# A change to a kernel

A Trainium2 kernel in raw Bass. Each change is traced through the code before it is run; then its result is given, and at the end why.

## The inputs

The reference program's inputs, by name, type and shape:

~~~text
L0_attn_x: float32 [4, 1024, 256]
L0_attn_w_attn: float32 [256, 768]
L0_attn_w_proj: float32 [256, 256]
L0_ffn_wqkv: float32 [2, 256, 1536]
L0_ffn_q_scale: float32 [2, 64]
L0_ffn_k_scale: float32 [2, 64]
L0_ffn_wo: float32 [2, 512, 256]
L0_ffn_ln_g: float32 [2, 256]
L0_ffn_ln_b: float32 [2, 256]
L0_ffn_w1: float32 [2, 256, 1364]
L0_ffn_b1: float32 [2, 1364]
L0_ffn_w2: float32 [2, 682, 256]
L0_ffn_b2: float32 [2, 256]
L1_attn_Wq: float32 [256, 256]
L1_attn_bq: float32 [256]
L1_attn_Wk: float32 [256, 256]
L1_attn_bk: float32 [256]
L1_attn_Wv: float32 [256, 256]
L1_attn_bv: float32 [256]
L1_attn_Wu: float32 [256, 256]
L1_attn_bu: float32 [256]
L1_attn_Wo: float32 [256, 256]
L1_attn_bo: float32 [256]
L1_attn_ln_w: float32 [256]
L1_attn_ln_b: float32 [256]
L1_ffn_W1: float32 [1024, 256]
L1_ffn_b1: float32 [1024]
L1_ffn_W2: float32 [256, 1024]
L1_ffn_b2: float32 [256]
~~~

## The kernel

This version passes the check below. Parts that the changes do not touch are left out, as marked.

~~~python
from contextlib import ExitStack
import numpy as np
import concourse.bass as bass
from concourse import mybir
F32 = mybir.dt.float32
F32R = mybir.dt.float32r
BF16 = mybir.dt.bfloat16
ALU = mybir.AluOpType
ACT = mybir.ActivationFunctionType
AX = mybir.AxisListType
P = 128
B, N, D = 4, 1024, 256
TB = N // P
NT = B * TB
KD = D // P
DEPTH = 2
NRUN = 2 * DEPTH
HEADS, DH = 8, 64
INNER = HEADS * DH
KI = INNER // P
HID = D * 4 * 2 // 3
CH = -(-HID // P)
HTAIL = HID - (CH - 1) * P
TAILG = 64
U = 4
NIT = NT // U
GRP = NIT
SCALE = 8.0
BIG = -3.0e38
H0, D0 = 16, 16
VA = D0 + 1
# ... lines 32 to 37 stand in the diff
def shape_constants():
    f = np.float32
# ... lines 40 to 44 left out
    base = (half + f(0.4 * DH)) / f(1.4 * DH)
    power = (t - f(N // 2)) / f(64.0)
    sc = np.power(base[None, :], power[:, None]).astype(f)
# ... lines 48 to 69 left out
def build(nc, a, out):
    ctx = ExitStack()
    with ctx:
        scope = [ctx]
        def sb(name, shape, dt=F32):
            return scope[-1].enter_context(nc.sbuf_tensor(name, shape, dt))
        def sem(name):
            return ctx.enter_context(nc.semaphore(name))
# ... lines 78 to 81 left out
        bank = [ctx.enter_context(nc.psum_tensor(f"bank{i}", [P, 512], F32)) for i in range(8)]
        X = sb("X", [P, NT, D])
# ... lines 84 to 98 left out
        brow = sb("brow", [P, D])
        vec = sb("vec", [P, 32])
        bias1 = sb("bias1", [P, 2 * CH + 4])
# ... lines 102 to 108 left out
        s_prepA, s_prepB, s_prepV, s_prepP = sem("prepA"), sem("prepB"), sem("prepV"), sem("prepP")
# ... lines 110 to 122 left out
        V = [sb(f"V{i}", [P, INNER]) for i in range(U)]
# ... lines 124 to 127 left out
        rs = sb("rsum", [P, HEADS])
        OTh, OTl = sb("OT_hi", [P, INNER], F32R), sb("OT_lo", [P, INNER], F32R)
# ... lines 130 to 141 stand in the diff
        scope.pop().close()
        scope.append(ExitStack())
# ... lines 144 to 161 left out
        dn = sb("den", [P, H0])
        y0 = sb("y0", [P, D])
# ... lines 164 to 170 stand in the diff
            return x[:, KD * D * i:KD * D * (i + n)].rearrange("p (k n) -> p k n", k=KD)
        wkv, wqg, wug, wog = (gate_weight(raw, i, n) for i, n in ((0, 2), (2, 1), (3, 1), (4, 1)))
# ... lines 173 to 191 left out
        s_ld = [sem(f"s_ld{i}") for i in range(U)]
        s_st = [sem(f"s_st{i}") for i in range(U)]
        s_stb = sem("s_stb")
        s_x = [sem(f"s_x{i}") for i in range(2)]
        s_passed = ctx.enter_context(nc.semaphore("s_passed"))
        s_peHT, s_acHT, s_dvHT, s_peV, s_acV, s_plRN = sem("s_peHT"), sem("s_acHT"), sem("s_dvHT"), sem("s_peV"), sem("s_acV"), sem("s_plRN")
        s_peQK, s_acSQ, s_dvRT, s_dvSS, s_plAD, s_dvQN, s_peKT, s_acKT, s_dvKT = ([sem(f"{x}{j}") for j in "qk"] for x in ("s_peQK", "s_acSQ", "s_dvRT", "s_dvSS", "s_plAD", "s_dvQN", "s_peKT", "s_acKT", "s_dvKT"))
        s_peS, s_dvMX, s_acEX, s_plPN, s_pePT, s_acPT = ([sem(f"{x}{g}") for g in range(NG)] for x in ("s_peS", "s_dvMX", "s_acEX", "s_plPN", "s_pePT", "s_acPT"))
        s_pePV, s_dvRS = ([sem(f"{x}{h}") for h in range(2)] for x in ("s_pePV", "s_dvRS"))
# ... lines 201 to 207 stand in the diff
        z_acV, z_peTQ, z_acTQ, z_peAT, z_dvAT, z_peNU = sem("z_acV"), sem("z_peTQ"), sem("z_acTQ"), sem("z_peAT"), sem("z_dvAT"), sem("z_peNU")
        z_peDL, z_acSC, z_acCY, z_dvDN, z_dvRC, z_dvY = sem("z_peDL"), sem("z_acSC"), sem("z_acCY"), sem("z_dvDN"), sem("z_dvRC"), sem("z_dvY")
        z_peTY, z_acTY, z_dvTY, z_pePR, z_dvX, z_plMG = sem("z_peTY"), sem("z_acTY"), sem("z_dvTY"), sem("z_pePR"), sem("z_dvX"), sem("z_plMG")
        z_dvYS, z_dvYA, z_plYR, z_dvYN = sem("z_dvYS"), sem("z_dvYA"), sem("z_plYR"), sem("z_dvYN")
        z_peTK, z_acTK, z_peYB = sem("z_peTK"), sem("z_acTK"), sem("z_peYB")
        s_acHH = sem("s_acHH")
        g_peKV, g_dvKV, g_acK, g_peKK, g_dvC, g_peQ = sem("g_peKV"), sem("g_dvKV"), sem("g_acK"), sem("g_peKK"), sem("g_dvC"), sem("g_peQ")
        g_acQ, g_peO, g_dvS2, g_dvA2, g_acO, g_plR2 = sem("g_acQ"), sem("g_peO"), sem("g_dvS2"), sem("g_dvA2"), sem("g_acO"), sem("g_plR2")
        g_peU, g_dvO, g_plO, g_dvU = sem("g_peU"), sem("g_dvO"), sem("g_plO"), sem("g_dvU")
        g_plBO = sem("g_plBO")
        everything = [s_raw, s_raw2, s_small, s_prepA, s_prepB, s_prepV, s_prepP, s_stb, *s_x, *s_ld, *s_st,
# ... lines 219 to 225 stand in the diff
                      z_dvYS, z_dvYA, z_plYR, z_dvYN, z_peTK, z_acTK, z_peYB, g_peKV, g_dvKV,
                      g_acK, g_peKK, g_dvC, g_peQ, g_acQ, g_peO, g_dvS2, g_dvA2, g_acO, g_plR2, g_peU, g_dvO, g_plO,
                      g_dvU, g_plBO]
        def tensor_program(e):
            prep = {'raw': 0, 'raw2': 0, 'small': 0, 'A': 0, 'B': 0, 'V': 0, 'P': 0}
            def inside(T):
                return not isinstance(T, int) or 0 <= T < NT
            def loop(n, body):
                with e.Fori(0, n) as i:
                    body(i)
            def three(o, lh, ll, rh, rl, start, stop):
                e.matmul(o, lh, rh, start=start, stop=False)
                e.matmul(o, lh, rl, start=False, stop=False)
                return e.matmul(o, ll, rh, start=False, stop=stop)
# ... lines 240 to 273 left out
            def pass_A(run):
# ... lines 275 to 282 left out
                def proj(o, u, c0, n):
                    for k in range(KD):
                        w = (slice(None), k, slice(c0, c0 + n))
                        lt = slice(k * P, (k + 1) * P)
# ... lines 287 to 363 left out
                def wo_(T, u):
# ... lines 365 to 367 left out
                    for c in range(KI):
                        lt = slice(c * P, (c + 1) * P)
# ... lines 370 to 445 left out
            def prep_F():
# ... lines 447 to 455 left out
                for c in range(CF):
# ... lines 457 to 459 left out
                for k in range(KD):
                    for c in range(CF):
                        e.transpose(bank[4 + c // 2][:, (2 * (c % 2) + k) * P:(2 * (c % 2) + k + 1) * P], Wb[:, k * FF + c * P:k * FF + (c + 1) * P], identf).then_inc(s_prepP, 1)
                        prep['P'] += 1
# ... lines 464 to 475 stand in the diff
                    e.wait_ge(s_dvXN, U * G + U + OFF)
                    e.wait_ge(s_dvLO, 2 * G + OFF)
                    for k in range(KD):
# ... lines 479 to 494 stand in the diff
                    tail = l0 and c == CH - 1
                    if c == 0:
# ... lines 497 to 538 stand in the diff
                if l0:
                    prep_w2()
                    e.wait_ge(s_prepA, prep['A'] + OFF)
# ... lines 542 to 550 stand in the diff
            def loads_lin():
                prep['raw'] += 32
            def linear_attention():
# ... lines 554 to 557 left out
                e.wait_ge(s_prepB, prep['B'] + OFF)
# ... lines 559 to 568 left out
                def proj(o, th, tl, wh, wl, c0, n):
                    for k in range(KD):
                        lt, c = (slice(k * P, (k + 1) * P), slice(c0, c0 + n))
# ... lines 572 to 683 left out
            def gated_attention():
# ... lines 685 to 691 left out
                def tr(b, t):
                    T = TB * b + t
                    e.wait_ge(z_dvXN, NT + T + 1 + OFF)
                    e.wait_ge(z_dvHT, NT + T + OFF)
                    e.wait_ge(z_dvTY, NT + TB * b + OFF)
                    for k in range(KD):
                        i = e.transpose(bank[0][:, k * P:(k + 1) * P], Xn1[t % 2][:, k * P:(k + 1) * P], identf)
                    i.then_inc(z_peTR, 1)
# ... lines 700 to 756 left out
                def pr(b, t):
# ... lines 758 to 763 left out
                    for k in range(KD):
                        lt = slice(k * P, (k + 1) * P)
# ... lines 766 to 810 left out
        def scalar_program(e):
# ... lines 812 to 814 left out
            def loop(n, body):
                with e.Fori(0, n) as i:
                    body(i)
# ... lines 818 to 854 left out
            def pass_A(run):
# ... lines 856 to 870 left out
                def tr_(T, u, j):
                    r = u % 2
                    hi = qTh[r][:, :] if j == 0 else kTh[:, :, r, :]
# ... lines 874 to 976 left out
            def prep_F():
                Wa, Wb = (raw[:, 0:CF * D], raw2[:, 0:2048])
# ... lines 979 to 985 left out
                for c in range(CF):
                    for k in range(KD):
                        prep['P'] += 1
                for k in range(KD):
                    for c in range(CF):
                        prep['P'] += 1
# ... lines 992 to 1049 stand in the diff
            def loads_lin():
                prep['raw'] += 32
            def linear_attention():
                e.wait_ge(s_raw, prep['raw'] + OFF)
                e.activation(flat(wa_h[:, :, :]), flat(wa), ACT.Copy).then_inc(s_prepA, 1)
                e.activation(flat(wp_h[:, :, :]), flat(wp), ACT.Copy).then_inc(s_prepA, 1)
# ... lines 1056 to 1058 left out
                e.wait_ge(s_prepB, prep['B'] + OFF)
# ... lines 1060 to 1128 left out
            def gated_attention():
# ... lines 1130 to 1135 left out
                def tr(b, t):
                    T = TB * b + t
                    e.wait_ge(z_peTR, NT + T + 1 + OFF)
                    e.activation(h1h[:, :, t * P:(t + 1) * P], bank[0][:, 0:D].rearrange('p (k x) -> p k x', k=KD), ACT.Copy).then_inc(z_acHT, 1)
# ... lines 1140 to 1199 left out
        def vector_program(e):
# ... lines 1201 to 1203 left out
            def loop(n, body):
                with e.Fori(0, n) as i:
                    body(i)
# ... lines 1207 to 1226 left out
            def ln_pass():
# ... lines 1228 to 1243 left out
                def two(i, last):
# ... lines 1245 to 1259 left out
            def prep_A():
# ... lines 1261 to 1265 left out
                for w in sections:
                    prep['A'] += 1
                    e.wait_ge(s_prepA, prep['A'] + OFF)
                    e.tensor_tensor(wq_l[:, :, w], raw3[:, :, w], wq_h[:, :, w].bitcast(F32), ALU.subtract).then_inc(s_prepV, 1)
# ... lines 1270 to 1272 left out
                e.tensor_tensor(flat(wo_l[:, :, :]), raw2[:, 0:KI * D], flat(wo_h[:, :, :]).bitcast(F32), ALU.subtract).then_inc(s_prepV, 1)
# ... lines 1274 to 1279 left out
                e.wait_ge(s_prepV, prep['V'] + OFF)
# ... lines 1281 to 1292 stand in the diff
                for u in range(U):
                    i = e.bn_aggr(mv[:, u, :], st[:, u, :])
                i.then_inc(s_dvAG, 1)
            def pass_A(run):
                R0 = NT * run
                def ht(T, u):
                    e.wait_ge(s_acHT, R0 + T + 1 + OFF)
                    e.tensor_tensor(hTl[u % 2][:, :], bank[1][:, 0:D], hTh[u % 2][:, :].bitcast(F32), ALU.subtract).then_inc(s_dvHT, 1)
# ... lines 1301 to 1330 left out
                def tr_(T, u, j):
                    r = u % 2
                    hi = qTh[r][:, :] if j == 0 else kTh[:, :, r, :]
                    lo = qTl[r][:, :] if j == 0 else kTl[:, :, r, :]
# ... lines 1335 to 1355 left out
                def extra(it, u):
                    last = isinstance(it, int) and it == NIT - 1
# ... lines 1358 to 1464 left out
            def prep_F():
# ... lines 1466 to 1474 left out
                for c in range(CF):
                    for k in range(KD):
                        prep['P'] += 1
                for k in range(KD):
                    for c in range(CF):
                        prep['P'] += 1
                e.wait_ge(s_prepP, prep['P'] + OFF)
                for c in range(CF):
                    src = bank[c // 2][:, 2 * (c % 2) * P:2 * (c % 2) * P + D]
                    e.tensor_copy(w1_h[:, :, c * P:(c + 1) * P], src.rearrange('p (k f) -> p k f', k=KD)).then_inc(s_prepV, 1)
                    prep['V'] += 1
# ... lines 1486 to 1492 stand in the diff
                e.wait_ge(s_prepP, prep['P'] + OFF)
            def ffn(pas, cb, l0, final=False, next_loads=None):
                nch = CH if l0 else CF
                G0 = GRP * pas
                R = Y if l0 else X
                def norm_rows(n):
                    G = G0 + n
                    e.wait_ge(s_plRV, 2 * G + 2 + OFF)
# ... lines 1501 to 1583 stand in the diff
            def merge():
                def body(n):
                    v, w = (X[:, bass.ds(U * n, U), :], Y[:, bass.ds(U * n, U), :])
                    e.scalar_tensor_tensor(flat(v), flat(w), 0.5, flat(v), ALU.mult, ALU.add).then_inc(s_mdvY, 1)
                loop(GRP, body)
                e.wait_ge(s_mdvY, GRP + OFF)
            def loads_lin():
                prep['raw'] += 32
            def linear_attention():
                e.wait_ge(s_raw, prep['raw'] + OFF)
                e.wait_ge(s_prepA, prep['A'] + 2 + OFF)
                e.tensor_tensor(flat(wa_l[:, :, :]), flat(wa), flat(wa_h[:, :, :]).bitcast(F32), ALU.subtract).then_inc(s_prepV, 1)
                e.tensor_tensor(flat(wp_l[:, :, :]), flat(wp), flat(wp_h[:, :, :]).bitcast(F32), ALU.subtract).then_inc(s_prepV, 1)
# ... lines 1597 to 1720 left out
            def gated_attention():
# ... lines 1722 to 1744 left out
                def tr(b, t):
                    T = TB * b + t
                    e.wait_ge(z_acHT, NT + T + 1 + OFF)
                    e.tensor_tensor(h1l[:, :, t * P:(t + 1) * P], bank[0][:, 0:D].rearrange('p (k x) -> p k x', k=KD), h1h[:, :, t * P:(t + 1) * P].bitcast(F32), ALU.subtract).then_inc(z_dvHT, 1)
# ... lines 1749 to 1861 left out
        def gpsimd_program(e):
# ... lines 1863 to 1865 left out
            def loop(n, body):
                with e.Fori(0, n) as i:
                    body(i)
# ... lines 1869 to 1879 left out
            def ln_pass():
# ... lines 1881 to 1885 left out
                def two(i, last):
# ... lines 1887 to 1932 left out
            def ffn_stats(pas, l0, n):
                G = GRP * pas + n
                e.wait_ge(s_dvAG, G + 1 + OFF)
                e.tensor_tensor(rv[:, :], mv[:, :, 1], eps[:, 0:U], ALU.add).then_inc(s_plRV, 1)
                e.wait_ge(s_plRV, 2 * G + 1 + OFF)
                e.tensor_tensor(rv[:, :], rv[:, :], mhalf[:, 0:U], ALU.pow).then_inc(s_plRV, 1)
            def pass_A(run):
# ... lines 1940 to 1956 left out
                def pn_(T, u, gi):
                    G = R0 + T
                    e.wait_ge(s_dvRS[gi // 2], G + 1 + OFF)
                    pair = Pb[gi][:, :].rearrange('p (h k) -> p h k', h=2)
# ... lines 1961 to 1966 left out
                def extra(it, u):
                    last = isinstance(it, int) and it == NIT - 1
# ... lines 1969 to 2007 left out
            def prep_w1():
# ... lines 2009 to 2011 left out
                pieces = [(main, HID, main), (0, 0, main), (2 * main, main, HTAIL), (2 * main + TAILG, HID + main, HTAIL)]
                prep['V'] += 2
                for i, (d0, s0, n) in enumerate(pieces):
# ... lines 2015 to 2021 stand in the diff
            def ternary(W):
# ... lines 2023 to 2029 left out
            def prep_F():
                Wa, Wb = (raw[:, 0:CF * D], raw2[:, 0:2048])
# ... lines 2032 to 2038 left out
                for c in range(CF):
                    for k in range(KD):
                        prep['P'] += 1
                for k in range(KD):
                    for c in range(CF):
                        prep['P'] += 1
# ... lines 2045 to 2069 stand in the diff
                    next_loads()
                group(0, False)
                loop(GRP - 2, lambda i: group(i + 1, False))
                group(GRP - 1, True)
                e.wait_ge(s_dvYB, U * (G0 + GRP) + OFF)
            def merge():
                e.wait_ge(s_mdvY, GRP + OFF)
            def loads_lin():
                prep['raw'] += 32
            def linear_attention():
                e.wait_ge(s_raw, prep['raw'] + OFF)
                for i in range(2):
                    e.memset(qkp[i][:, :, :, :], 0.0).then_inc(s_prepB, 1)
                    e.memset(va[i][:, :, D0:VA], 1.0).then_inc(s_prepB, 1)
                    e.memset(va[i][:, :, VA:32], 0.0).then_inc(s_prepB, 1)
# ... lines 2085 to 2194 left out
        def sync_program(e):
# ... lines 2196 to 2198 left out
            def loop(n, body):
                with e.Fori(0, n) as i:
                    body(i)
# ... lines 2202 to 2217 left out
            def ln_pass():
# ... lines 2219 to 2223 left out
                def two(i, last):
# ... lines 2225 to 2267 left out
            def ffn_load(pas, n):
                e.wait_ge(s_dvXN, U * (GRP * pas + n) + OFF)
                T = U * n
                e.dma_start(HB[:, :, 0:P], Y[:, bass.ds(T, U), 0:P]).then_inc(s_sHB, 16)
                src = yb[bass.ds(P * T + n // 2, U * P), :].rearrange('(u p) c -> p u c', p=P)
                e.dma_start(HB[:, :, P:D], src).then_inc(s_sHB, 16)
            def pass_A(run):
                def extra(it, u):
                    last = isinstance(it, int) and it == NIT - 1
# ... lines 2277 to 2343 left out
            def prep_F():
                Wa, Wb = (raw[:, 0:CF * D], raw2[:, 0:2048])
                e.dma_start(bias1[:, 0:CF], a['L1_ffn_b1'].rearrange('(c p) -> p c', p=P), allow_slow_non_contiguous=True).then_inc(s_small, 16)
                prep['small'] += 16
                e.dma_start(brow[:, :], a['L1_ffn_b2'].rearrange('(a n) -> a n', a=1).to_broadcast([P, D])).then_inc(s_small, 16)
# ... lines 2349 to 2352 left out
                for c in range(CF):
                    for k in range(KD):
                        prep['P'] += 1
                for k in range(KD):
                    for c in range(CF):
                        prep['P'] += 1
# ... lines 2359 to 2365 stand in the diff
            def ffn(pas, cb, l0, final=False, next_loads=None):
                G0 = GRP * pas
                def w2_(n):
                    G = G0 + n
                    if l0 or final:
                        e.wait_ge(s_dvYB, U * G + U + OFF)
                        T = U * n
                        if l0:
                            dst = ya[bass.ds(P * T + n // 2 + 1, U * P), :].rearrange('(u p) c -> p u c', p=P)
                            e.dma_start(dst, Y[:, bass.ds(T, U), P:D]).then_inc(s_stb, 16)
                        else:
                            e.dma_start(out_v[:, bass.ds(T, U), :], X[:, bass.ds(T, U), :]).then_inc(s_stb, 16)
                def group(n, last):
                    if l0 and (not last):
                        ffn_load(pas, n + 1)
                    w2_(n)
                if l0:
                    ffn_load(pas, 1)
                    prep_w1()
                    prep_w2()
                    e.wait_ge(s_prepA, prep['A'] + OFF)
                    e.wait_ge(s_prepV, prep['V'] + OFF)
                    e.wait_ge(s_prepB, prep['B'] + OFF)
                    next_loads()
                w2_(0)
                loop(GRP - 2, lambda i: group(i + 1, False))
                group(GRP - 1, True)
                e.wait_ge(s_dvYB, U * (G0 + GRP) + OFF)
                if l0:
                    e.wait_ge(s_stb, 16 * (G0 + GRP) + OFF)
                if final:
                    e.wait_ge(s_stb, 16 * GRP * (NRUN + 1) + OFF)
            def merge():
                e.wait_ge(s_mdvY, GRP + OFF)
# ... lines 2400 to 2404 left out
            def linear_attention():
# ... lines 2406 to 2408 left out
                e.wait_ge(s_prepB, prep['B'] + OFF)
# ... lines 2410 to 2509 left out
~~~

## The check

Each version is built for the chip and then run in the instruction-level simulator with its race detector on. The run must end, and the outputs must be finite and agree with the reference within bounds. A version can fail by a data race, a semaphore race, a deadlock, NaN or inf, wrong values, a read of memory that it has not written, or a refusal by the build. The simulator fills memory that was never written with NaN and refuses most reads of bytes that still belong to an earlier tile.

## Change 1, to the kernel above

~~~diff
--- before.py
+++ after.py
@@ -32,6 +32,8 @@
 FF = 1024
 CF = FF // P
 HALF = CF // 2
+RING = 4
+LAST0 = (CH - 1) * GRP * NRUN
 OFF = 16
 PAIRS = [(0, 2), (1, 3), (4, 6), (5, 7)]
 NG = len(PAIRS)
@@ -130,12 +132,16 @@
         scope.pop().close()
         scope.append(ExitStack())
         w1_h, w1_l = sb("w1_hi", [P, KD, (2 * CH - 1) * P], F32R), sb("w1_lo", [P, KD, (2 * CH - 1) * P], F32R)
-        w2_h, w2_l = sb("w2_hi", [P, CF, D], F32R), sb("w2_lo", [P, CF, D], F32R)
+        w2_h = sb("w2_hi", [P, CF, D], F32R)
+        brows, bone = sb("bias_rows", [P, 2 * D], F32R), sb("bias_one", [P, P], F32R)
+        w2_l = sb("w2_lo", [P, CF, D], F32R)
         Xn = sb("Xn", [P, U, D])
-        gTh, gTl = sb("gT_hi", [P, KD, 512], F32R), sb("gT_lo", [P, KD, 512], F32R)
+        gTh = [sb(f"gT_hi{i}", [P, KD, 512], F32R) for i in range(2)]
+        gTl = [sb(f"gT_lo{i}", [P, KD, 512], F32R) for i in range(2)]
         gate = [sb(f"gate{i}", [P, 512]) for i in range(2)]
         hid = [sb(f"hid{i}", [P, 512]) for i in range(2)]
-        hidh, hidl = sb("hid_hi", [P, CF, 512], F32R), sb("hid_lo", [P, CF, 512], F32R)
+        hidh, hidl = sb("hid_hi", [P, CH - 1, 512], F32R), sb("hid_lo", [P, CH - 1, 512], F32R)
+        hidt = sb("hid_tail", [P, 512], F32R)
         gF = [sb(f"gT_full{k}", [P, 512]) for k in range(KD)]
         thr = sb("thr", [P, 4])
         ones = sb("ones", [P, P])
@@ -164,7 +170,7 @@
         yTh, yTl = sb("yT0_hi", [P, D], F32R), sb("yT0_lo", [P, D], F32R)
         scope.pop().close()
         scope.append(ExitStack())
-        sb("kept_ternary", [P, 2 * KD * (2 * CH - 1) * P + CF * D])
+        sb("kept_ternary", [P, 2 * KD * (2 * CH - 1) * P + CF * D + 2 * D + P])
         wgate = raw[:, 0:5 * KD * D]
         wg_h, wg_l = sb("wgate_hi", [P, 5 * KD * D], F32R), sb("wgate_lo", [P, 5 * KD * D], F32R)
         def gate_weight(x, i, n=1):
@@ -201,7 +207,7 @@
         s_acOT, s_dvOT, s_peWO, s_dvY, s_plM0, s_dvST = sem("s_acOT"), sem("s_dvOT"), sem("s_peWO"), sem("s_dvY"), sem("s_plM0"), sem("s_dvST")
         s_dvAG, s_plRV, s_dvXN, s_peTR, s_acHI, s_dvLO = sem("s_dvAG"), sem("s_plRV"), sem("s_dvXN"), sem("s_peTR"), sem("s_acHI"), sem("s_dvLO")
         s_dvGH, s_peG, s_peA, s_acU, s_dvHD, s_xxHH = sem("s_dvGH"), sem("s_peG"), sem("s_peA"), sem("s_acU"), sem("s_dvHD"), sem("s_xxHH")
-        s_dvHL, s_peW2, s_dvYB, s_plB2, s_sHB, s_mdvY = sem("s_dvHL"), sem("s_peW2"), sem("s_dvYB"), sem("s_plB2"), sem("s_sHB"), sem("s_mdvY")
+        s_dvHL, s_peW2, s_dvYB, s_peHF, s_sHB, s_mdvY = sem("s_dvHL"), sem("s_peW2"), sem("s_dvYB"), sem("s_peHF"), sem("s_sHB"), sem("s_mdvY")
         s_lndvST, s_lndvAG, s_lnplRV, s_lndvXN, s_lnsST = sem("s_lndvST"), sem("s_lndvAG"), sem("s_lnplRV"), sem("s_lndvXN"), sem("s_lnsST")
         z_dvST, z_dvAG, z_plRV, z_dvXN, z_peTR, z_acHT = sem("z_dvST"), sem("z_dvAG"), sem("z_plRV"), sem("z_dvXN"), sem("z_peTR"), sem("z_acHT")
         z_dvHT, z_peQK, z_peV, z_acRL, z_acEX, z_dvQK = sem("z_dvHT"), sem("z_peQK"), sem("z_peV"), sem("z_acRL"), sem("z_acEX"), sem("z_dvQK")
@@ -219,7 +225,7 @@
                       s_peHT, s_acHT, s_dvHT, s_peV, s_acV, s_plRN, *s_peQK, *s_acSQ, *s_dvRT, *s_dvSS, *s_plAD, *s_dvQN, *s_peKT,
                       *s_acKT, *s_dvKT, *s_peS, *s_dvMX, *s_acEX, *s_plPN, *s_pePT, *s_acPT, *s_pePV, *s_dvRS,
                       s_acOT, s_dvOT, s_peWO, s_dvY, s_plM0, s_dvST, s_dvAG, s_plRV, s_dvXN, s_peTR, s_acHI, s_dvLO,
-                      s_dvGH, s_peG, s_peA, s_acU, s_dvHD, s_xxHH, s_acHH, s_dvHL, s_peW2, s_dvYB, s_plB2, s_sHB, s_mdvY,
+                      s_dvGH, s_peG, s_peA, s_acU, s_dvHD, s_xxHH, s_acHH, s_dvHL, s_peW2, s_dvYB, s_peHF, s_sHB, s_mdvY,
                       s_lndvST, s_lndvAG, s_lnplRV, s_lndvXN, s_lnsST, z_dvST, z_dvAG, z_plRV, z_dvXN, z_peTR, z_acHT,
                       z_dvHT, z_peQK, z_peV, z_acRL, z_acEX, z_dvQK, z_acV, z_peTQ, z_acTQ, z_peAT, z_dvAT, z_peNU,
                       z_peDL, z_acSC, z_acCY, z_dvDN, z_dvRC, z_dvY, z_peTY, z_acTY, z_dvTY, z_pePR, z_dvX, z_plMG,
@@ -464,12 +470,12 @@
                 for c in range(CF):
                     prep['V'] += 1
                     prep['V'] += 1
-                prep['V'] += 1
+                prep['V'] += 3
                 e.wait_ge(s_prepA, prep['A'] + OFF)
                 e.wait_ge(s_prepV, prep['V'] + OFF)
                 e.wait_ge(s_prepP, prep['P'] + OFF)
             def ffn(pas, cb, l0, final=False, next_loads=None):
-                nch = CH if l0 else CF
+                nch, LAG, TRAT = (CH, 2, 3) if l0 else (CF, 3, 5)
                 G0 = GRP * pas
                 def tr(n):
                     G = G0 + n
@@ -479,16 +485,17 @@
                         for u in range(U):
                             i = e.transpose(bank[k][:, u * P:(u + 1) * P], Xn[:, u, k * P:(k + 1) * P], identf)
                         i.then_inc(s_peTR, 1)
-                def w1mm(o, col):
+                def w1mm(o, col, par):
+                    hi, lo = gTh[par], gTl[par]
                     for k in range(KD):
                         w = (slice(None), k, slice(col, col + P))
                         if l0:
-                            i = three(o, w1_h[w], w1_l[w], gTh[:, k, :], gTl[:, k, :], k == 0, k == KD - 1)
+                            i = three(o, w1_h[w], w1_l[w], hi[:, k, :], lo[:, k, :], k == 0, k == KD - 1)
                         else:
-                            e.matmul(o, w1_h[w], gTh[:, k, :], start=k == 0, stop=False)
-                            i = e.matmul(o, w1_h[w], gTl[:, k, :], start=False, stop=k == KD - 1)
+                            e.matmul(o, w1_h[w], hi[:, k, :], start=k == 0, stop=False)
+                            i = e.matmul(o, w1_h[w], lo[:, k, :], start=False, stop=k == KD - 1)
                     return i
-                def piece(n, c):
+                def piece(n, c, par):
                     ci = cb + nch * n + c
                     G = G0 + n
                     bg, ba = (bank[2 + 2 * (c % 2)], bank[3 + 2 * (c % 2)])
@@ -497,42 +504,49 @@
                         e.wait_ge(s_dvLO, 2 * G + 2 + OFF)
                     e.wait_ge(s_dvHD if l0 else s_acU, ci - 1 + OFF)
                     if l0:
-                        w1mm(bg[:, :], (CH - 1) * P + c * P).then_inc(s_peG, 1)
+                        w1mm(bg[:, :], (CH - 1) * P + c * P, par).then_inc(s_peG, 1)
                         if not tail:
-                            w1mm(ba[:, :], c * P).then_inc(s_peA, 1)
+                            w1mm(ba[:, :], c * P, par).then_inc(s_peA, 1)
                     else:
-                        w1mm(bg[:, :], c * P).then_inc(s_peG, 1)
-                def w2mm(u, c):
-                    o = bank[6 + u % 2][:, 0:D]
-                    lt = slice(u * P, (u + 1) * P)
-                    if l0 and c == CH - 1:
-                        e.matmul(o, hidh[:, c, lt], w2_h[:, c, :], start=False, stop=False)
-                        i = e.matmul(o, hidh[:, c, lt], w2_l[:, c, :], start=False, stop=True)
-                    elif l0:
-                        i = three(o, hidh[:, c, lt], hidl[:, c, lt], w2_h[:, c, :], w2_l[:, c, :], c == 0, False)
-                    else:
-                        e.matmul(o, hidh[:, c, lt], w2_h[:, c, :], start=c == 0, stop=False)
-                        i = e.matmul(o, hidl[:, c, lt], w2_h[:, c, :], start=False, stop=c == nch - 1)
-                    return i
-                def w2_(n):
+                        w1mm(bg[:, :], c * P, par).then_inc(s_peG, 1)
+                def w2_(n, c, par):
                     G = G0 + n
-                    for u0 in (0, 2):
-                        for c0, c1 in ((0, nch - 2), (nch - 2, nch)):
-                            for u in (u0, u0 + 1):
-                                if c0 == 0:
-                                    e.wait_ge(s_dvYB, U * G + u - 1 + OFF)
-                                for c in range(c0, c1):
-                                    if u == 0:
-                                        e.wait_ge(s_dvHL, cb + nch * n + c + 1 + OFF)
-                                    i = w2mm(u, c)
-                                if c0 > 0:
-                                    i.then_inc(s_peW2, 1)
-                def group(n, last):
+                    acc = (bank[6], bank[7]) if l0 or par == 0 else (bank[3], bank[5])
+                    e.wait_ge(s_dvHL, cb + nch * n + c + 1 + OFF)
+                    last = c == nch - 1
+                    for u in range(U):
+                        o = acc[u // 2][:, u % 2 * D:u % 2 * D + D]
+                        lt = slice(u * P, (u + 1) * P)
+                        opens = c == 0 and u % 2 == 0
+                        if opens:
+                            e.wait_ge(s_dvYB, U * (G - (1 if l0 else 2)) + u + 2 + OFF)
+                        if not l0:
+                            if opens:
+                                e.matmul(acc[u // 2][:, :], bone[:, :], brows[:, :], start=True, stop=False, skip_group_check=True)
+                            e.matmul(o, hidh[:, c % RING, lt], w2_h[:, c, :], start=False, stop=False, skip_group_check=True)
+                            i = e.matmul(o, hidl[:, c % RING, lt], w2_h[:, c, :], start=False, stop=last, skip_group_check=True)
+                        elif last:
+                            e.matmul(o, hidt[:, lt], w2_h[:, c, :], start=False, stop=False, skip_group_check=True)
+                            i = e.matmul(o, hidt[:, lt], w2_l[:, c, :], start=False, stop=True, skip_group_check=True)
+                        else:
+                            e.matmul(o, hidh[:, c, lt], w2_h[:, c, :], start=opens, stop=False, skip_group_check=True)
+                            e.matmul(o, hidh[:, c, lt], w2_l[:, c, :], start=False, stop=False, skip_group_check=True)
+                            i = e.matmul(o, hidl[:, c, lt], w2_h[:, c, :], start=False, stop=False, skip_group_check=True)
+                        if last:
+                            i.then_inc(s_peW2, 1)
+                    if not last:
+                        i.then_inc(s_peHF, 1)
+                def group(n, par):
+                    first = isinstance(n, int) and n == 0
+                    final_ = isinstance(n, int) and n == GRP - 1
                     for c in range(nch):
-                        piece(n, c)
-                    if not last:
-                        tr(n + 1)
-                    w2_(n)
+                        piece(n, c, par)
+                        if c == TRAT and not final_:
+                            tr(n + 1)
+                        if c >= LAG:
+                            w2_(n, c - LAG, par)
+                        elif not first:
+                            w2_(n - 1, c - LAG + nch, 1 - par)
                 if l0:
                     prep_w1()
                 tr(0)
@@ -542,9 +556,11 @@
                     e.wait_ge(s_prepV, prep['V'] + OFF)
                     e.wait_ge(s_prepB, prep['B'] + OFF)
                     next_loads()
-                group(0, False)
-                loop(GRP - 2, lambda i: group(i + 1, False))
-                group(GRP - 1, True)
+                group(0, 0)
+                loop(GRP // 2 - 1, lambda i: (group(2 * i + 1, 1), group(2 * i + 2, 0)))
+                group(GRP - 1, 1)
+                for c in range(nch - LAG, nch):
+                    w2_(GRP - 1, c, 1)
                 e.wait_ge(s_dvYB, U * (G0 + GRP) + OFF)
             def merge():
                 e.wait_ge(s_mdvY, GRP + OFF)
@@ -992,58 +1008,68 @@
                 for c in range(CF):
                     prep['V'] += 1
                     prep['V'] += 1
-                prep['V'] += 1
+                prep['V'] += 3
                 e.wait_ge(s_prepA, prep['A'] + OFF)
                 e.wait_ge(s_prepV, prep['V'] + OFF)
                 e.wait_ge(s_prepP, prep['P'] + OFF)
             def ffn(pas, cb, l0, final=False, next_loads=None):
-                nch = CH if l0 else CF
+                nch, TRAT = (CH, 3) if l0 else (CF, 5)
                 G0 = GRP * pas
-                def tr(n):
+                def tr(n, par):
                     G = G0 + n
+                    e.wait_ge(s_peG, cb + nch * (n - 1) + OFF)
                     for k in range(KD):
                         e.wait_ge(s_peTR, 2 * G + k + 1 + OFF)
                         if l0:
                             e.activation(gF[k][:, :], bank[k][:, :], ACT.Identity, bias=vec[:, 4 + k:5 + k], scale=vec[:, k:k + 1]).then_inc(s_acHI, 1)
                         else:
-                            e.activation(gTh[:, k, :], bank[k][:, :], ACT.Copy).then_inc(s_acHI, 1)
+                            e.activation(gTh[par][:, k, :], bank[k][:, :], ACT.Copy).then_inc(s_acHI, 1)
+                def slot_free(n, c):
+                    G = G0 + n
+                    base = LAST0 + (CF - 1) * (G - GRP * NRUN)
+                    if c >= RING:
+                        e.wait_ge(s_peHF, base + c - RING + 1 + OFF)
+                    elif c == RING - 1:
+                        e.wait_ge(s_peW2, U * G + OFF)
+                    else:
+                        e.wait_ge(s_peHF, base - (CF - 1) + c + CF - RING + 1 + OFF)
                 def piece(n, c):
                     ci = cb + nch * n + c
                     G = G0 + n
-                    bg, ba = (bank[2 + 2 * (c % 2)], bank[3 + 2 * (c % 2)])
+                    bg = bank[2 + 2 * (c % 2)]
                     p2 = c % 2
                     tail = l0 and c == CH - 1
                     m = HTAIL if tail else P
                     gp = slice(TAILG, TAILG + HTAIL) if tail else slice(0, P)
+                    e.wait_ge(s_peG, ci + 1 + OFF)
                     if l0:
-                        e.wait_ge(s_peG, ci + 1 + OFF)
                         e.wait_ge(s_dvHD, ci - 1 + OFF)
                         e.activation(gate[p2][0:m, :], bg[gp, :], ACT.Gelu, bias=bias1[gp, CH + c:CH + c + 1]).then_inc(s_acU, 1)
                     else:
-                        e.wait_ge(s_peG, ci + 1 + OFF)
                         e.wait_ge(s_dvHL, ci - 1 + OFF)
                         e.activation(hid[p2][:, :], bg[:, :], ACT.Relu, bias=bias1[:, c:c + 1]).then_inc(s_acU, 1)
                         if c % 2 == 1:
                             e.wait_ge(s_acU, ci + 1 + OFF)
-                            e.wait_ge(s_peW2, U * G + OFF)
-                            e.activation(hidh[:, c, :], hid[p2][:, :], ACT.Copy).then_inc(s_acHH, 1)
-                def group(n, last):
+                            slot_free(n, c)
+                            e.activation(hidh[:, c % RING, :], hid[p2][:, :], ACT.Copy).then_inc(s_acHH, 1)
+                def group(n, par):
+                    final_ = isinstance(n, int) and n == GRP - 1
                     for c in range(nch):
                         piece(n, c)
-                    if not last:
-                        tr(n + 1)
+                        if c == TRAT and not final_:
+                            tr(n + 1, 1 - par)
                 if l0:
                     prep_w1()
-                tr(0)
+                tr(0, 0)
                 if l0:
                     prep_w2()
                     e.wait_ge(s_prepA, prep['A'] + OFF)
                     e.wait_ge(s_prepV, prep['V'] + OFF)
                     e.wait_ge(s_prepB, prep['B'] + OFF)
                     next_loads()
-                group(0, False)
-                loop(GRP - 2, lambda i: group(i + 1, False))
-                group(GRP - 1, True)
+                group(0, 0)
+                loop(GRP // 2 - 1, lambda i: (group(2 * i + 1, 1), group(2 * i + 2, 0)))
+                group(GRP - 1, 1)
                 e.wait_ge(s_dvYB, U * (G0 + GRP) + OFF)
             def merge():
                 e.wait_ge(s_mdvY, GRP + OFF)
@@ -1281,12 +1307,14 @@
                 e.wait_ge(s_prepB, prep['B'] + OFF)
             def ffn_source(l0, n, u):
                 return HB[:, u, :] if l0 else tile(X, U * n + u)
-            def ffn_stats(pas, l0, n):
+            def ffn_stats(pas, l0, n, u0=0, u1=U):
                 G = GRP * pas + n
                 if l0:
                     e.wait_ge(s_sHB, 32 * (G + 1) + OFF)
-                for u in range(U):
+                for u in range(u0, u1):
                     i = e.bn_stats(st[:, u, :], ffn_source(l0, n, u))
+                if u1 < U:
+                    return
                 i.then_inc(s_dvST, 1)
                 e.wait_ge(s_dvST, G + 1 + OFF)
                 e.sem_inc(s_passed, 1)
@@ -1486,7 +1514,14 @@
                     src2 = bank[4 + c // 2][:, 2 * (c % 2) * P:2 * (c % 2) * P + D]
                     e.tensor_copy(w2_h[:, c, :], src2).then_inc(s_prepV, 1)
                     prep['V'] += 1
-                e.tensor_scalar(brow[:, :], brow[:, :], 0.5, None, ALU.mult).then_inc(s_prepV, 1)
+                two = brow[:, :].unsqueeze(1).to_broadcast([P, 2, D])
+                pair = brows[:, :].rearrange('p (a c) -> p a c', a=2)
+                e.memset(bone[:, :].bitcast(F32), 1.0 / TAILG).then_inc(s_prepV, 1)
+                prep['V'] += 1
+                e.tensor_copy(pair, two).then_inc(s_prepV, 1)
+                prep['V'] += 1
+                e.wait_ge(s_prepV, prep['V'] + OFF)
+                e.tensor_tensor(pair[TAILG:P], two[TAILG:P], pair[TAILG:P].bitcast(F32), ALU.subtract).then_inc(s_prepV, 1)
                 prep['V'] += 1
                 e.wait_ge(s_prepA, prep['A'] + OFF)
                 e.wait_ge(s_prepV, prep['V'] + OFF)
@@ -1501,83 +1536,118 @@
                     e.wait_ge(s_peTR, 2 * G + OFF)
                     for u in range(U):
                         e.tensor_scalar(Xn[:, u, :], ffn_source(l0, n, u), mv[:, u, 0:1], rv[:, u:u + 1], ALU.subtract, ALU.mult).then_inc(s_dvXN, 1)
-                def tr(n):
+                def tr(n, par):
                     G = G0 + n
                     for k in range(KD):
+                        hi, lo = gTh[par][:, k, :], gTl[par][:, k, :]
                         e.wait_ge(s_acHI, 2 * G + k + 1 + OFF)
                         full = bank[k]
                         if l0:
                             full = gF[k]
-                            e.tensor_copy(gTh[:, k, :], full[:, :]).then_inc(s_dvGH, 1)
+                            e.tensor_copy(hi, full[:, :]).then_inc(s_dvGH, 1)
                             e.wait_ge(s_dvGH, 2 * G + k + 1 + OFF)
-                        e.tensor_tensor(gTl[:, k, :], full[:, :], gTh[:, k, :].bitcast(F32), ALU.subtract).then_inc(s_dvLO, 1)
-                def piece(n, c):
+                        e.tensor_tensor(lo, full[:, :], hi.bitcast(F32), ALU.subtract).then_inc(s_dvLO, 1)
+                def slot_free(n, c):
+                    G = G0 + n
+                    base = LAST0 + (CF - 1) * (G - GRP * NRUN)
+                    if c >= RING:
+                        e.wait_ge(s_peHF, base + c - RING + 1 + OFF)
+                    elif c == RING - 1:
+                        e.wait_ge(s_peW2, U * G + OFF)
+                    else:
+                        e.wait_ge(s_peHF, base - (CF - 1) + c + CF - RING + 1 + OFF)
+                def gated_piece(n, c):
                     ci = cb + nch * n + c
                     G = G0 + n
                     bg, ba = (bank[2 + 2 * (c % 2)], bank[3 + 2 * (c % 2)])
                     p2 = c % 2
-                    tail = l0 and c == CH - 1
+                    tail = c == CH - 1
                     m = HTAIL if tail else P
-                    lo = hidl[:, c, :]
-                    if l0:
+                    hi = hidt[0:m, :] if tail else hidh[:, c, :]
+                    lo = hidt[TAILG:TAILG + m, :] if tail else hidl[:, c, :]
+                    e.wait_ge(s_acU, ci + 1 + OFF)
+                    if not tail:
+                        e.wait_ge(s_peA, (CH - 1) * G + c + 1 + OFF)
+                    e.scalar_tensor_tensor(hid[p2][0:m, :], (bg if tail else ba)[0:m, :], bias1[0:m, c:c + 1], gate[p2][0:m, :], ALU.add, ALU.mult).then_inc(s_dvHD, 1)
+                    e.wait_ge(s_dvHD, ci + 1 + OFF)
+                    if tail:
+                        e.wait_ge(s_peW2, U * G + OFF)
+                    else:
+                        e.wait_ge(s_peHF, (CH - 1) * (G - 1) + c + 1 + OFF)
+                    e.tensor_copy(hi, hid[p2][0:m, :]).then_inc(s_xxHH, 1)
+                    e.wait_ge(s_xxHH, ci + 1 + OFF)
+                    e.tensor_tensor(lo, hid[p2][0:m, :], hi.bitcast(F32), ALU.subtract).then_inc(s_dvHL, 1)
+                def relu_piece(n, c):
+                    ci = cb + nch * n + c
+                    i2 = HALF * (G0 + n - GRP * NRUN) + c // 2 + 1
+                    p2 = c % 2
+                    hi, lo = hidh[:, c % RING, :], hidl[:, c % RING, :]
+                    slot_free(n, c)
+                    if c % 2 == 0:
                         e.wait_ge(s_acU, ci + 1 + OFF)
-                        if not tail:
-                            e.wait_ge(s_peA, (CH - 1) * G + c + 1 + OFF)
-                        e.scalar_tensor_tensor(hid[p2][0:m, :], (bg if tail else ba)[0:m, :], bias1[0:m, c:c + 1], gate[p2][0:m, :], ALU.add, ALU.mult).then_inc(s_dvHD, 1)
-                        e.wait_ge(s_dvHD, ci + 1 + OFF)
-                        e.wait_ge(s_peW2, U * G + OFF)
-                        e.tensor_copy(hidh[0:m, c, :], hid[p2][0:m, :]).then_inc(s_xxHH, 1)
-                        e.wait_ge(s_xxHH, ci + 1 + OFF)
-                        if tail:
-                            lo = hidh[TAILG:TAILG + HTAIL, c, :]
+                        e.tensor_copy(hi, hid[p2][:, :]).then_inc(s_xxHH, 1)
+                        e.wait_ge(s_xxHH, CH * GRP * NRUN + i2 + OFF)
                     else:
-                        e.wait_ge(s_peW2, U * G + OFF)
-                        if c % 2 == 0:
-                            ei = HALF * (G - GRP * NRUN) + c // 2
-                            e.wait_ge(s_acU, ci + 1 + OFF)
-                            e.tensor_copy(hidh[:, c, :], hid[p2][:, :]).then_inc(s_xxHH, 1)
-                            e.wait_ge(s_xxHH, CH * GRP * NRUN + ei + 1 + OFF)
-                        else:
-                            e.wait_ge(s_acHH, HALF * (G - GRP * NRUN) + c // 2 + 1 + OFF)
-                    e.tensor_tensor(lo, hid[p2][0:m, :], hidh[0:m, c, :].bitcast(F32), ALU.subtract).then_inc(s_dvHL, 1)
-                def w2_(n):
+                        e.wait_ge(s_acHH, i2 + OFF)
+                    e.tensor_tensor(lo, hid[p2][:, :], hi.bitcast(F32), ALU.subtract).then_inc(s_dvHL, 1)
+                def w2_(n, par, u0, u1):
                     G = G0 + n
-                    for u in range(U):
-                        i_ = U * G + u
-                        o = bank[6 + u % 2][:, 0:D]
-                        e.wait_ge(s_peW2, i_ + 1 + OFF)
-                        if u == 0 and not l0:
-                            e.wait_ge(s_plB2, G - GRP * NRUN + 1 + OFF)
+                    acc = (bank[6], bank[7]) if l0 or par == 0 else (bank[3], bank[5])
+                    for u in range(u0, u1):
+                        o = acc[u // 2][:, u % 2 * D:u % 2 * D + D]
+                        e.wait_ge(s_peW2, U * G + u + 1 + OFF)
                         v = tile(R, U * n + u)
                         if l0:
                             e.tensor_tensor(v, o, v, ALU.add).then_inc(s_dvYB, 1)
                         else:
                             e.scalar_tensor_tensor(v, o, 0.5, v, ALU.mult, ALU.add).then_inc(s_dvYB, 1)
-                def group(n, last):
-                    for c in range(nch):
-                        piece(n, c)
-                        if c == 0 and (not last):
+                def gated_group(n, par):
+                    first = isinstance(n, int) and n == 0
+                    more = not (isinstance(n, int) and n == GRP - 1)
+                    for c in range(CH):
+                        gated_piece(n, c)
+                        if c == 0 and more:
                             ffn_stats(pas, l0, n + 1)
-                        if c == 2 and (not last):
+                        if c == 1 and not first:
+                            w2_(n - 1, 1 - par, 0, U)
+                        if c == 2 and more:
                             norm_rows(n + 1)
-                    if not last:
-                        tr(n + 1)
-                    w2_(n)
+                        if c == 3 and more:
+                            tr(n + 1, 1 - par)
+                def relu_group(n, par):
+                    first = isinstance(n, int) and n == 0
+                    more = not (isinstance(n, int) and n == GRP - 1)
+                    for c in range(CF):
+                        relu_piece(n, c)
+                        if c == 0 and more:
+                            ffn_stats(pas, l0, n + 1, 0, 2)
+                        if c == 1 and more:
+                            ffn_stats(pas, l0, n + 1, 2, U)
+                        if c == 3 and more:
+                            norm_rows(n + 1)
+                        if c == 5 and more:
+                            tr(n + 1, 1 - par)
+                        if c == 6 and not first:
+                            w2_(n - 1, 1 - par, 0, 2)
+                        if c == 7 and not first:
+                            w2_(n - 1, 1 - par, 2, U)
+                group = gated_group if l0 else relu_group
                 if not l0:
                     ffn_stats(pas, l0, 0)
                 norm_rows(0)
                 if l0:
                     prep_w1()
-                tr(0)
+                tr(0, 0)
                 if l0:
                     prep_w2()
                     e.wait_ge(s_prepA, prep['A'] + OFF)
                     e.wait_ge(s_prepV, prep['V'] + OFF)
                     e.wait_ge(s_prepB, prep['B'] + OFF)
                     next_loads()
-                group(0, False)
-                loop(GRP - 2, lambda i: group(i + 1, False))
-                group(GRP - 1, True)
+                group(0, 0)
+                loop(GRP // 2 - 1, lambda i: (group(2 * i + 1, 1), group(2 * i + 2, 0)))
+                group(GRP - 1, 1)
+                w2_(GRP - 1, 1, 0, U)
                 e.wait_ge(s_dvYB, U * (G0 + GRP) + OFF)
                 if l0:
                     e.wait_ge(s_stb, 16 * (G0 + GRP) + OFF)
@@ -2015,7 +2085,7 @@
                     prep['A'] += 1
                     prep['V'] += 1
             def prep_w2():
-                e.memset(hidh[:, CH - 1, :].bitcast(F32), 1.0).then_inc(s_prepB, 1)
+                e.memset(hidt[:, :].bitcast(F32), 1.0).then_inc(s_prepB, 1)
                 prep['A'] += 1
                 prep['V'] += 3
                 prep['B'] += 1
@@ -2045,25 +2115,18 @@
                 for c in range(CF):
                     prep['V'] += 1
                     prep['V'] += 1
-                prep['V'] += 1
+                prep['V'] += 3
                 e.wait_ge(s_prepA, prep['A'] + OFF)
                 e.wait_ge(s_prepV, prep['V'] + OFF)
                 e.wait_ge(s_prepP, prep['P'] + OFF)
             def ffn(pas, cb, l0, final=False, next_loads=None):
                 nch = CH if l0 else CF
                 G0 = GRP * pas
-                def bias_rows(n):
-                    e.wait_ge(s_dvXN, U * (G0 + n) + U + OFF)
-                    v = X[:, bass.ds(U * n, U), :]
-                    e.tensor_tensor(v, v, brow[:, :].unsqueeze(1).to_broadcast([P, U, D]), ALU.add).then_inc(s_plB2, 1)
                 def group(n, last):
                     if not last:
                         ffn_stats(pas, l0, n + 1)
-                        if not l0:
-                            bias_rows(n + 1)
                 if not l0:
                     ffn_stats(pas, l0, 0)
-                    bias_rows(0)
                 if l0:
                     prep_w1()
                     prep_w2()
@@ -2359,7 +2422,7 @@
                 for c in range(CF):
                     prep['V'] += 1
                     prep['V'] += 1
-                prep['V'] += 1
+                prep['V'] += 3
                 e.wait_ge(s_prepA, prep['A'] + OFF)
                 e.wait_ge(s_prepV, prep['V'] + OFF)
                 e.wait_ge(s_prepP, prep['P'] + OFF)
~~~

### Trace

1. The diff, hunk by hunk.
   - Constants: RING=4, LAST0=(6-1)*8*4=160.
   - Buffers: `brows` and `bone` are new between `w2_h` and `w2_l`, `gTh`/`gTl` become pairs, `hidh`/`hidl` shrink from 8 to 5 slots, and `hidt` is new.
   - `kept_ternary` grows by 2*D+P words.
   - Semaphores: `s_plB2` becomes `s_peHF`, also in `everything`.
   - Tensor queue: prep['V'] goes to 3. The second matmul is interleaved with lag 2 (gated) or 3 (relu). Accumulators are banks 6,7, plus banks 3,5 for odd relu groups.
   - Scalar queue: `tr` takes a parity and waits on `s_peG`, and `slot_free` is new.
   - Vector queue: `ffn_stats` can be split, bias rows are built in `prep_F`, and `w2_` for a group moves into the following group.
   - GpSimd queue: the memset goes to `hidt`, and `bias_rows` is removed.
   - Sync queue: only prep['V'] += 3; `ffn_load` and `w2_` keep their order.

2. Constants: HID=682, CH=6, HTAIL=42, CF=8, GRP=8, U=4, NRUN=4. The gated pass has 6 chunks per group and the relu pass has 8.

3. Are the bias rows right and counted? The vector queue makes three increments: memset `bone` to 1/64, copy into `brows`, then subtract on partitions 64 to 127. Each queue adds 3. Rows 0–63 hold the rounded bias and rows 64–127 the remainder, so 64*(hi+lo)/64 gives the bias. Evacuation scales by 0.5, matching the former 0.5 on `brow`. The subtract waits on the copy by `e.wait_ge(s_prepV, prep['V'] + OFF)`, and its inputs both start at partition 64, the same quadrant, as the Trainium skill's VectorE page asks.

4. Do the bias rows survive another scope? Allocation order is `w1_h`, `w1_l`, `w2_h`, `brows`, `bone`. The kept region is 5632+2048+512+128 words, exactly their sum. Growth in the ffn scope is +8 KiB (gT), -12 KiB (hid), +2 KiB (`hidt`), +2.5 KiB (bias), a net 512 bytes. The gated scope grows 2.5 KiB; its total cannot be formed from the printed lines.

5. Does `s_peHF` count correctly? Gated groups give 5 each, 160 over four passes, equal to LAST0; relu groups give 7. `slot_free` at c=5 waits for base+2, which is chunk 1 of the same group, the former holder of slot 1. At c=3 the former holder is chunk 7 of the previous group, covered by `s_peW2` at U*G. At c=2 it is chunk 6, count base-7+7=base, correct. In the gated pass, chunk 4 waits for 5*(G-1)+5, the previous group's chunk 4.

6. Is a PSUM bank opened too early? For a relu group with u=2, the open waits for `U * (G - 2) + 4`, so both halves of that bank from two groups back have been read. The gated open waits one group back. `start` is set only on the first matmul per bank; the Trainium skill's PSUM page says such a clear covers the whole bank, and the second half's first matmul then finds its bits clear and overwrites. In the relu case the bias matmul covers all 512 columns. Closed.

7. Is `gTh[par]` free when it is rewritten? Scalar `tr(n+1, 1-par)` waits `s_peG` at cb+nch*n, so every gate matmul of group n-1 is done, and the vector writes follow `s_acHI`. Closed.

8. Do the queues in the gated pass still meet? Tensor order in group 1: piece 0, w2(0,4), piece 1, w2(0,5), and so on. w2(0,5) needs `s_dvHL` of group 0 chunk 5, already produced in vector group 0. So `s_peW2` for group 0 arrives during group 1, and on that side vector `w2_(0)` can run.

9. Vector order in group 0: piece 0, stats(1), piece 1, piece 2, norm(1), piece 3, tr(1), pieces 4 and 5. There is no evacuation of group 0 here, because `if c == 1 and not first` skips it and it now belongs to group 1. Group 1 runs: `gated_piece(1, 0)`, then `if c == 0 and more: ffn_stats(pas, l0, n + 1)`, that is stats(2), then piece 1, and only then `w2_(0)`, whose four `s_dvYB` increments come last.

10. What does stats(2) need? `e.wait_ge(s_sHB, 32 * (G + 1) + OFF)` with G=G0+2 asks for 32*(G0+3) above OFF. Each `ffn_load` adds two DMA increments of 16, 32 in all. In pass 0 the threshold is 96, so the load for group 2 must have been issued and landed.

11. Who issues that load? The sync queue runs `ffn_load(pas, 1)`, the prep waits, `w2_(0)`, and then `loop(GRP - 2, ...)`, whose first trip is group(1): `ffn_load(pas, 2)` and then `w2_(1)`. Sync `w2_(0)` starts with `e.wait_ge(s_dvYB, U * G + U + OFF)`, for pass 0 the value 4+OFF. Those four increments are vector `w2_(0)`. Load 2 therefore comes after vector `w2_(0)`, while vector `w2_(0)` comes after stats(2), which needs load 2.

12. Could some unseen line issue load 2 earlier? `HB` has one slot, and load n waits `s_dvXN` at U*(G0+n), so load 2 needs norm(1), which runs inside this ffn's group 0. Sync's `ffn` is printed in full and issues loads 1 to 7 in that order, with load 0 made elsewhere: 8 per pass, agreeing with the threshold 32*(G+1). No extra load fits that count. Before the change the vector `group(0)` ended with `w2_(0)`, so sync passed its wait before the next stats; the move removed that.

13. Does the rest drain around it? Vector stops at `s_sHB`, sync at `s_dvYB`, GpSimd at `s_dvAG` for group 2, and tensor stalls at a later piece on `s_dvHD`. Nothing else increments `s_dvYB` or issues the load in the printed lines, and the cycle does not depend on timing.

14. Relu pass: stats read `X` directly and sync only stores, so this cycle does not arise there; its order (w2 of n-1 at chunks 6 and 7) meets the tensor queue's order.

15. Weighing: the bias, ring, bank and parity changes close. The cycle vector stats(2) → load 2 → sync `w2_(0)` → vector `w2_(0)` → stats(2) occurs in the first gated pass, in group 1, on every schedule. The run is forecast to stop there; the gated scope's unseen space total is a small remaining doubt.

Verdict before the run: it deadlocks (chance of passing: 3 in 100).

### Result

The version deadlocked.

~~~text
DeadlockException: Deadlock detected!
simulate(): machine quiescent with 22 timeline(s) still parked — deadlock:
  core 0 I-15239: parked on SemWait { wait: SyncWait { sync_type: semaphore, id: 184, ant_name: Some("s_peG"), wait_mode: sem_ge_reg, wait_value: None, wait_reg: Some("Activation_tmp_15236") }, receive_overhead_ns: 4 }
  core 0 I-20104: parked on SemWait { wait: SyncWait { sync_type: semaphore, id: 193, ant_name: Some("s_sHB"), wait_mode: sem_ge_reg, wait_value: None, wait_reg: Some("DVE_tmp_20101") }, receive_overhead_ns: 7 }
  core 0 I-2010: parked on SemWait { wait: SyncWait { sync_type: semaphore, id: 191, ant_name: Some("s_dvYB"), wait_mode: sem_ge_reg, wait_value: None, wait_reg: Some("PE_tmp_2007") }, receive_overhead_ns: 29 }
[cut]
~~~

## Why change 1 failed

Another version passed the same check. Against the failing version:

~~~diff
--- before.py
+++ after.py
@@ -1595,7 +1595,7 @@
                     acc = (bank[6], bank[7]) if l0 or par == 0 else (bank[3], bank[5])
                     for u in range(u0, u1):
                         o = acc[u // 2][:, u % 2 * D:u % 2 * D + D]
-                        e.wait_ge(s_peW2, U * G + u + 1 + OFF)
+                        e.wait_ge(s_peW2, U * G + u - u % 2 + 2 + OFF)
                         v = tile(R, U * n + u)
                         if l0:
                             e.tensor_tensor(v, o, v, ALU.add).then_inc(s_dvYB, 1)
@@ -2438,9 +2438,9 @@
                             e.dma_start(dst, Y[:, bass.ds(T, U), P:D]).then_inc(s_stb, 16)
                         else:
                             e.dma_start(out_v[:, bass.ds(T, U), :], X[:, bass.ds(T, U), :]).then_inc(s_stb, 16)
-                def group(n, last):
-                    if l0 and (not last):
-                        ffn_load(pas, n + 1)
+                def group(n):
+                    if l0:
+                        ffn_load(pas, n + 2)
                     w2_(n)
                 if l0:
                     ffn_load(pas, 1)
@@ -2450,9 +2450,10 @@
                     e.wait_ge(s_prepV, prep['V'] + OFF)
                     e.wait_ge(s_prepB, prep['B'] + OFF)
                     next_loads()
-                w2_(0)
-                loop(GRP - 2, lambda i: group(i + 1, False))
-                group(GRP - 1, True)
+                group(0)
+                loop(GRP - 3, lambda i: group(i + 1))
+                w2_(GRP - 2)
+                w2_(GRP - 1)
                 e.wait_ge(s_dvYB, U * (G0 + GRP) + OFF)
                 if l0:
                     e.wait_ge(s_stb, 16 * (G0 + GRP) + OFF)
~~~

The wait cycle closes in group 1 of the first gated pass. `gated_group` moved the evacuation of group 0 into group 1: after piece 0 comes `ffn_stats(pas, l0, n + 1)`, and only at `c == 1` comes `w2_(n - 1, 1 - par, 0, U)`. Stats for group 2 wait for `s_sHB` at 32*(2+1)=96 above OFF. The third load is `ffn_load(pas, 2)`, which the sync queue issues in `group(1)`, after `w2_(0)`; that waits for `s_dvYB` at 4. Those four increments are the vector evacuation still behind the stats.

The message shows DVE I-20104 on `s_sHB`. PE I-2010 on `s_dvYB` is likely the opening matmul of group 1, which needs 2. Activation I-15239 on `s_peG` is likely piece 3 of group 1, which needs 10. The sync queue's own line falls in the cut part.

The repair issues `ffn_load(pas, n + 2)` before `w2_(n)`, starting at `group(0)`. Load 2 then needs only `s_dvXN` at 8, from group 0's `norm_rows(1)`. `loop(GRP - 3, ...)` issues loads 3 to 7, so the counts hold and the cycle is cured.

The rule comes from the code: each queue runs in order and no other printed line gives these increments. A chip would hang too; the Trainium skill's hang page names unsatisfiable semaphore waits as a usual cause. Not run there.

The trace in hindsight. The forecast was right, by the true cause: steps 9 to 12 decided it. The result settles that no left-out line supplies load 2, and that the gated scope's space total (step 4) did not stop the run.

Step 13 is false in "tensor stalls at a later piece on `s_dvHD`". Piece 2 of group 1 needs `s_dvHD` at 7, which `gated_piece(1, 0)` supplies. By the code the queue then stops in `w2_(1, 0)` on `s_dvYB` at 2; the message shows PE parked on `s_dvYB` but prints no count.

Step 15 is false in "The bias, ring, bank and parity changes close". Step 6 tested only the opening of a bank. The vector read at u=0 waits for `s_peW2` at U*G+1, while u=1's matmuls, done at U*G+2, write the other half of the same bank. This run did not reach that read; the version that passed also raises that wait, so that both halves of the bank are done before either is read.

To carry over. When a software pipeline moves a consumer's work into the next iteration, walk every other queue that waits for its increments, DMA queues included, and check that none of them must first issue what the consumer now waits for earlier.
